# A change to a kernel

A Trainium2 kernel in raw Bass. Each change is traced through the code before it is run; then its result is given, and at the end why.

## The kernel

This version passes the check below. Parts that the changes do not touch are left out, as marked.

~~~python
from contextlib import ExitStack
import concourse.bass as bass
from concourse import mybir
F32 = mybir.dt.float32
F32R = mybir.dt.float32r
BF16 = mybir.dt.bfloat16
I32 = mybir.dt.int32
U16 = mybir.dt.uint16
ALU = mybir.AluOpType
ACT = mybir.ActivationFunctionType
AX = mybir.AxisListType
P = 128
D = 512
DC = D // P
NB_SAMPLES = 64
C = 64
T = NB_SAMPLES * C
BLK = 512
SUB = BLK // P
NBLK = T // BLK
SPB = BLK // C
HID = 4 * D
HC = HID // P
GROUP = 64
E = 8
RANK = 16
NT = T // P
PT = 8
KT = 12
KD = 2
EPS = 1.1920928955078125e-07
SCALE_FLOOR = 1.0011717677116394e-08
UW = 2 * D
UNITS = [u for j in range(HC) for u in ([("up", j), ("down", j // 2)] if j % 2 == 0 else [("up", j)])]
NU = len(UNITS)
def units_of(j):
    return [k for k, u in enumerate(UNITS) if u == ("up", j) or (j % 2 == 0 and u == ("down", j // 2))]
FRONT_AT = {1: ("t0",), 2: ("t1",), 3: ("xa",), 5: ("h0",), 7: ("h1",)}
def names_in_order(first):
    mix = ["mix0", "mix1"]
    if first:
# ... lines 42 to 52 left out
FIRST = names_in_order(True)
REST = names_in_order(False)
TAIL = ["ss", "t0", "t1", "xa", "h0", "h1"]
# ... lines 56 to 67 left out
def build(nc, x, idx7, idx6, cond_w, w_ffn, WcT, AT, Bt, scal, rwT, rb, ewT, eb, out):
    h_dram = nc.dram_tensor("h_scratch", (NT, P, DC, 2, P), F32, kind="Internal").ap()
    lead_dram = nc.dram_tensor("lead_scratch", (NT, P, D), F32, kind="Internal").ap()
    code_dram = nc.dram_tensor("code_scratch", (NT, P, 2 * D), BF16, kind="Internal").ap()
    x1_dram = nc.dram_tensor("x1_scratch", (T, D), F32, kind="Internal").ap()
    root = ExitStack()
    with root:
        def sb(name, shape, dt, ctx=root):
            return ctx.enter_context(nc.sbuf_tensor(name, shape, dt))
        def pb(name, shape, ctx=root, dt=F32):
            return ctx.enter_context(nc.psum_tensor(name, shape, dt))
        def sem(name):
            return root.enter_context(nc.semaphore(name))
        ident = sb("ident", [P, P], F32)
# ... lines 82 to 136 left out
        p2 = ExitStack()
        HO = D // 2
        bias_sb = sb("bias_sb", [P, 2, E, HO], F32, p2)
        wts = sb("wts", [P, 2, 2, D], F32, p2)
        pow_id = sb("pow_id", [P, E, P], BF16, p2)
        one_col = sb("one_col", [P, 1], F32, p2)
        lead_in = sb("lead_in", [P, 2, D], F32, p2)
        code_in = sb("code_in", [P, 2, 2, D], BF16, p2)
        c_ring = sb("c_ring", [P, 4, E], F32, p2)
        p3 = ExitStack()
        eb_sb = sb("eb_sb", [P, E, D], F32, p3)
        acc = sb("acc", [P, 2, D], F32, p3)
# ... lines 149 to 151 left out
        L = sb("L", [P, 2, E, HO], F32, p2)
# ... lines 153 to 156 left out
        m2 = sb("m2", [P, HO], F32, p2)
        lead = sb("lead", [P, 2, D], F32, p2)
        sgn = sb("sgn", [P, 2, E * HO], BF16, p2)
        slot_code = sb("slot_code", [P, 2, 2, D], U16, p2)
        digits = sb("digits", [P, 2, HO], F32, p2)
        plane = [pb(f"plane{s}", [P, 2, HO], p2) for s in range(4)]
        spare = [pb(f"spare{s}", [P, 2, HO], p2) for s in range(2)]
        code = [pb(f"code{s}", [P, 2, HO], p2) for s in range(2)]
        p2.close()
        p3 = ExitStack()
        ex = [pb(f"ex{s}", [P, D], p3) for s in range(E)]
# ... lines 168 to 211 left out
        b_const = sem("b_const")
# ... lines 213 to 215 left out
        evac = sem("evac")
        tour = sem("tour")
        lead_ready = sem("lead_ready")
        spilled = sem("spilled")
        signs = sem("signs")
        code_done = sem("code_done")
        code_read = sem("code_read")
        dec = sem("dec")
        eraw_in = [sem(f"eraw_in{e}") for e in range(E)]
        ehi = sem("ehi")
        elo = sem("elo")
        eb_in = sem("eb_in")
# ... lines 228 to 230 left out
        spill_in = [sem("spill_in0"), sem("spill_in1")]
        summed = sem("summed")
# ... lines 233 to 237 left out
        A_USES = len(FIRST) + (NBLK - 1) * len(REST) + len(TAIL)
        def l1_use(l, name):
            return use(l + 1, name)
        def act_halves(i, k):
            if isinstance(i, int) and i == 0:
                return k
            return 2 + (i - 1) * 6 + k
        def l1_halves(l, k):
            if isinstance(l, int) and l == NBLK - 1:
                return 2 + (NBLK - 1) * 6 + k
            return act_halves(l + 1, 2 + k)
        XB = x.rearrange("(i s p) t -> i p s t", s=SUB, p=P)
        X1B = x1_dram.rearrange("(i s p) t -> i p s t", s=SUB, p=P)
        HB = h_dram.rearrange("(i s) p c v k -> i c v p s k", s=SUB)
        HT = h_dram.rearrange("n p c v k -> n p (c v k)")
        OT = out.rearrange("(n p) d -> n p d", p=P)
        X1T = x1_dram.rearrange("(n p) d -> n p d", p=P)
        RWT = rwT.rearrange("(c p) (e o) -> e p c o", p=P, o=D)
        EWT = ewT.rearrange("(c p) (e o) -> e p c o", p=P, o=D)
        def one(ap, i):
            if isinstance(i, int):
                return ap[i]
            names = " ".join("abcdef"[:len(ap.shape) - 1])
            return ap[bass.ds(i, 1)].rearrange(f"z {names} -> (z a) {names[2:]}"
                                               .replace("(z a)", "(z a)"))
        @block.sync
        def _(sp):
# ... lines 265 to 270 left out
            def load_h(n, u):
                sp.dma_start(hb[:, u, :, :, :].bitcast(F32).rearrange("p c v k -> p (c v k)"), one(HT, n)).then_inc(hb_in[u], 16)
            sp.dma_start(subject_i[:, :], idx7).then_inc(subject_in, 16)
            for k in range(NU):
# ... lines 275 to 277 left out
                if k == 2:
                    sp.dma_start(x_mix[:, :, :], one(XB, 0)).then_inc(xmix_in, 16)
                    sp.dma_start(hid[:, 0, :].rearrange("p (c n) -> p c n", c=DC),
                                 AT.rearrange("(c p) n -> p c n", p=P)).then_inc(raw_small, 16)
# ... lines 282 to 288 left out
            sp.wait_ge(w_lo_ready, 3)
            sp.dma_start(x_res[:, :, :], one(XB, 0)).then_inc(xres_in, 16)
            with sp.Fori(1, NBLK) as i:
                mixed = sp.snap(use(i - 1, "mix1")[0] + 1)
                sp.wait_ge(drained, mixed)
                sp.dma_start(x_mix[:, :, :], one(XB, i)).then_inc(xmix_in, 16)
                gather_mix(i)
            sp.wait_ge(drained, use(NBLK - 1, f"gu{HC - 1}")[0] + 1)
# ... lines 297 to 303 left out
                    load_h(1, 1)
                if e == 5:
                    sp.wait_ge(h_stored, (NBLK - 1) * 128 + 64)
            def spill(n, u):
                sp.dma_start(one(lead_dram, n), lead[:, u, :]).then_inc(spilled, 16)
                sp.dma_start(one(code_dram, n), slot_code[:, u, :, :].bitcast(BF16).rearrange("p a n -> p (a n)")).then_inc(spilled, 16)
            def load_choices(n, u):
                sp.dma_start(lead_in[:, u, :], one(lead_dram, n)).then_inc(spill_in[u], 16)
                sp.dma_start(code_in[:, u, :, :].rearrange("p a n -> p (a n)"), one(code_dram, n)).then_inc(spill_in[u], 16)
            for u in range(2):
                sp.wait_ge(plane_filled, (u + 1) * PT)
                load_h(2 + u, u)
                sp.wait_ge(code_read, (u + 1) * 2)
                spill(u, u)
            sp.wait_ge(spilled, 64)
            load_choices(0, 0)
            load_choices(1, 1)
            with sp.Fori(1, NT // 2 - 1) as m:
                left = [sp.snap(m * (2 * PT) + (u + 1) * PT) for u in range(2)]
                chosen = [sp.snap(m * 4 + (u + 1) * 2) for u in range(2)]
                for u in range(2):
                    sp.wait_ge(plane_filled, left[u])
                    load_h(m * 2 + (2 + u), u)
                    sp.wait_ge(code_read, chosen[u])
                    spill(m * 2 + u, u)
            sp.wait_ge(plane_filled, (NT - 1) * PT)
            load_h(0, 0)
            for b in range(4):
                sp.wait_ge(plane_filled, (NT - 1) * PT + 4 + (b + 1))
                for e in (2 * b, 2 * b + 1):
                    sp.dma_start(eraw[:, e, :, :], EWT[e]).then_inc(eraw_in[e], 16)
                if b == 2:
                    sp.wait_ge(code_read, 2 * (NT - 1))
                    spill(NT - 2, 0)
            load_h(1, 1)
            sp.wait_ge(code_read, 2 * NT)
            sp.dma_start(xin[:, 0, :], X1T[0]).then_inc(x1_in[0], 16)
            sp.dma_start(eb_sb[:, :, :], eb).then_inc(eb_in, 16)
            sp.dma_start(xin[:, 1, :], X1T[1]).then_inc(x1_in[1], 16)
            load_choices(2, 0)
            spill(NT - 1, 1)
            def ahead(n, u, wait):
                if isinstance(n, int) and n == 0:
                    sp.wait_ge(bias_step, 1)
                else:
                    sp.wait_ge(exp_step, wait)
                sp.dma_start(xin[:, u, :], one(X1T, n + 2)).then_inc(x1_in[u], 16)
            def ahead_choices(n, u, wait):
                sp.wait_ge(summed, wait)
                load_choices(n + 3, 1 - u)
            for u in range(2):
                ahead(u, u, u * E + 1)
                ahead_choices(u, u, (u + 2) * E)
            with sp.Fori(1, NT // 2 - 2) as m:
                waits = [[sp.snap(m * (2 * E) + (u * E + k)) for k in (1, 2 * E)] for u in range(2)]
                for u in range(2):
                    ahead(m * 2 + u, u, waits[u][0])
                    ahead_choices(m * 2 + u, u, waits[u][1])
            sp.wait_ge(spilled, 32 * NT)
            for n in range(NT - 4, NT - 2):
                ahead(n, n % 2, n * E + 1)
                if n + 3 < NT:
                    ahead_choices(n, n % 2, (n + 2) * E)
            for u in range(2):
                sp.wait_ge(out_done[u], 16 * (NT // 2))
        @block.gpsimd
        def _(pool):
            nc.gpsimd.iota(adapter_i[:, :], pattern=[[0, 1]], base=0, channel_multiplier=1).then_inc(consts, 1)
            nc.gpsimd.memset(ident[:, :], 0.0).then_inc(ident_ready, 1)
            pool.wait_ge(ident_ready, 1)
            nc.gpsimd.affine_select(out=ident[:, :], in_=ident[:, :], compare_op=ALU.not_equal, fill=1.0,
# ... lines 375 to 377 left out
            def power(i):
                pool.wait_ge(drained, use(i + 1, "ss")[0] + 1)
                if not (isinstance(i, int) and i == 0):
                    pool.wait_ge(x1_ready, i * SUB)
                nc.gpsimd.tensor_tensor(inv[:, :], var[:, :], minus_half[:, :], ALU.pow).then_inc(inv_ready, 1)
# ... lines 383 to 387 left out
        def _(act):
# ... lines 389 to 435 left out
            def adapt(l):
                act.wait_ge(xa_masked, l + 1)
                nc.scalar.activation(xa_hi[:, :], xa[:, :], ACT.Copy).then_inc(xa_hi_ready, 1)
# ... lines 439 to 444 left out
            def send_h(l, u):
                n, s = l1_use(l, f"h{u}")
                act.wait_ge(drained, n + 1)
                for b in range(2):
                    for v in range(2):
                        dst = HB[l, 2 * u + b, v] if isinstance(l, int) else \
                            HB[bass.ds(l, 1), 2 * u + b, v].rearrange("z p s k -> (z p) s k")
                        act.dma_start(dst, ht[:, b, v, :].bitcast(F32).rearrange("p (s k) -> p s k", k=P))\
                            .then_inc(h_stored, 16)
            def store_h(l, u):
                copy_h(l, u)
                send_h(l, u)
            def store_x1(i):
                act.wait_ge(x1_ready, (i + 1) * SUB)
                act.dma_start(one(X1B, i), x_res[:, :, :]).then_inc(x1_stored, 16)
# ... lines 460 to 491 left out
            def split_router(e):
                act.wait_ge(rraw_in[e], 16)
                nc.scalar.activation(rw_hi[:, e, :, :], rraw[:, e, :, :], ACT.Copy).then_inc(rhi, 1)
# ... lines 495 to 507 left out
            send_h(NBLK - 1, 1)
            for e in range(5, E):
                split_router(e)
            act.wait_ge(b_const, 1)
            act.wait_ge(braw_in, 16)
            def seed(s, b):
                nc.scalar.activation(plane[b][:, :, :], bias_sb[:, s, 2 * b:2 * b + 2, :], ACT.Copy).then_inc(seeded, 1)
            def evacuate(n, s, planes=range(4)):
                for b in planes:
                    act.wait_ge(plane_filled, n * PT + (4 * s + b + 1))
                    nc.scalar.activation(L[:, s, 2 * b:2 * b + 2, :], plane[b][:, :, :], ACT.Copy).then_inc(evac, 1)
                    if not (isinstance(n, int) and n == NT - 1 and s == 1):
                        act.wait_ge(evac, n * PT + (4 * s + b + 1))
                        seed(1 - s, b)
            def stand(n, s):
                act.wait_ge(tour, n * (2 * KT) + (s + 1) * KT)
                if not isinstance(n, int) or n * 2 + s > 1:
                    act.wait_ge(code_done, n * 2 + (s - 1))
                flat = L[:, s, :, :].rearrange("p e n -> p (e n)")
                nc.scalar.activation(sgn[:, s, :], flat, ACT.Sign).then_inc(signs, 1)
                act.wait_ge(signs, n * 4 + (2 * s + 1))
                nc.scalar.activation(sgn[:, s, :], sgn[:, s, :], ACT.Relu, scale=255.0, bias=one_col[:, :]).then_inc(signs, 1)
            def router(n, u):
                evacuate(n, 0)
                if not (isinstance(n, int) and n == 0):
                    stand(n - 1, 1)
                evacuate(n, 1)
                stand(n, 0)
            def weigh(n, u, trip):
                act.wait_ge(spill_in[u], trip * 32 + 32)
                if not (isinstance(n, int) and n < 2):
                    act.wait_ge(summed, n * E - E)
                nc.scalar.activation(wts[:, u, 0, :], lead_in[:, u, :], ACT.Sigmoid).then_inc(w_ready, 1)
                nc.scalar.activation(wts[:, u, 1, :], lead_in[:, u, :], ACT.Sigmoid, scale=-1.0).then_inc(w_ready, 1)
            act.wait_ge(drained, A_USES - 1)
            seed(0, 0)
# ... lines 544 to 548 left out
            router(0, 0)
            router(1, 1)
            router(2, 0)
            with act.Fori(1, NT // 2 - 3) as m:
                router(m * 2 + 1, 1)
                router(m * 2 + 2, 0)
            weigh(0, 0, 0)
            weigh(1, 1, 0)
            for n in range(NT - 5, NT - 1):
                router(n, n % 2)
            def split_expert(e):
                act.wait_ge(eraw_in[e], 16)
                nc.scalar.activation(ew_hi[:, e, :, :], eraw[:, e, :, :], ACT.Copy).then_inc(ehi, 1)
# ... lines 562 to 575 left out
            def store(n, u):
                act.wait_ge(exp_step, n * E + E)
                act.dma_start(one(OT, n), res[:, u, :]).then_inc(out_done[u], 16)
            def load_h(n, u):
                act.dma_start(hb[:, u, :, :, :].bitcast(F32).rearrange("p c v k -> p (c v k)"), one(HT, n)).then_inc(hb_in[u], 16)
            def seed_expert(n, e):
                act.wait_ge(exp_step, n * E + (e + 1))
                nc.scalar.activation(ex[e][:, :], eb_sb[:, e, :], ACT.Copy).then_inc(ex_seeded, 1)
# ... lines 584 to 596 left out
        def _(dve):
# ... lines 598 to 666 left out
            def hidden(i, j):
                product(i, j)
                low_and_squares(i, j)
# ... lines 670 to 686 left out
            def adapt(l):
                n, s = l1_use(l, "xa")
                dve.wait_ge(filled, n + 1)
                if isinstance(l, int):
                    m = lmask[:, l * SPB:(l + 1) * SPB]
                else:
                    m = lmask[:, bass.ds(l * SPB, SPB)]
                nc.vector.tensor_tensor(xa[:, :].rearrange("p (b c) -> p b c", c=C),
                                        slot[s % 2][:, 0, :].rearrange("p (b c) -> p b c", c=C),
                                        m.unsqueeze(2).to_broadcast([P, SPB, C]), ALU.mult).then_inc(xa_masked, 1)
                dve.wait_ge(xa_hi_ready, l + 1)
                nc.vector.tensor_tensor(xa_lo[:, :], xa[:, :], xa_hi[:, :].bitcast(F32), ALU.subtract).then_inc(drained, 1)
            def split_h(l, u):
                n, s = l1_use(l, f"h{u}")
                dve.wait_ge(act_half, l1_halves(l, 2 + u) + 1)
                nc.vector.tensor_tensor(ht[:, :, 1, :], slot[s % 2][:, :, :], ht[:, :, 0, :].bitcast(F32),
                                        ALU.subtract).then_inc(drained, 1)
# ... lines 704 to 728 left out
            def split_router(e):
                dve.wait_ge(rhi, e + 1)
                nc.vector.tensor_tensor(rw_lo[:, e, :, :], rraw[:, e, :, :], rw_hi[:, e, :, :].bitcast(F32),
                                        ALU.subtract).then_inc(rlo, 1)
            finish(NBLK - 1)
            turn(NBLK - 1, 0)
            turn(NBLK - 1, 1)
            split_router(0)
            split_router(1)
            adapt(NBLK - 1)
            split_router(2)
            nc.vector.memset(one_col[:, :], 1.0).then_inc(b_const, 1)
            for e in range(E):
                nc.vector.tensor_scalar(pow_id[:, e, :], ident[:, :], float(2 ** (E - e)), None, ALU.mult).then_inc(b_const, 1)
            split_h(NBLK - 1, 0)
            split_router(3)
            split_h(NBLK - 1, 1)
# ... lines 746 to 748 left out
            tt = nc.vector.tensor_tensor
            FIELD = 0x7F800000
            FOLD = 0x7B80
            def highest(chosen):
                nc.vector.tensor_scalar(digits[:, 0, :].bitcast(I32), chosen.bitcast(I32), FIELD, None,
                                        ALU.bitwise_and).then_inc(dec, 1)
            def others(chosen):
                tt(digits[:, 1, :], chosen, digits[:, 0, :], ALU.subtract).then_inc(dec, 1)
            def keep(u, s):
                upper = digits[:, :, :].bitcast(U16).rearrange("p a (n b) -> p a n b", b=2)[:, :, :, 1]
                nc.vector.tensor_scalar(slot_code[:, u, :, s * HO:(s + 1) * HO], upper, FOLD, None,
                                        ALU.bitwise_and).then_inc(code_read, 1)
            def half(n, s, u, decode=True):
                cnt = [0]
                def step(ins):
                    ins.then_inc(tour, 1)
                    cnt[0] += 1
                def after(k):
                    dve.wait_ge(tour, n * (2 * KT) + (s * KT + k))
                ps = 1 - s
                pu = u if s == 1 else 1 - u
                do = slice(ps * HO, (ps + 1) * HO)
                chosen = code[ps][:, 0, :]
                def before(k):
                    return n * (2 * KD) + ((s - 1) * KD + k)
                dve.wait_ge(evac, n * PT + 4 * (s + 1))
                step(tt(top4[:, :, :], L[:, s, 0:4, :], L[:, s, 4:8, :], ALU.max))
                step(tt(low4[:, :, :], L[:, s, 0:4, :], L[:, s, 4:8, :], ALU.min))
                after(1)
                step(tt(top2[:, :, :], top4[:, 0:2, :], top4[:, 2:4, :], ALU.max))
                after(2)
                step(tt(low4[:, 0:2, :], low4[:, 0:2, :], low4[:, 2:4, :], ALU.max))
                step(tt(top4[:, 0:2, :], top4[:, 0:2, :], top4[:, 2:4, :], ALU.min))
                after(3)
                step(tt(m1[:, :], top2[:, 0, :], top2[:, 1, :], ALU.max))
                after(5)
                step(tt(low4[:, 0:2, :], low4[:, 0:2, :], top4[:, 0:2, :], ALU.max))
                step(tt(m2[:, :], top2[:, 0, :], top2[:, 1, :], ALU.min))
                after(7)
                step(tt(low4[:, 0, :], low4[:, 0, :], low4[:, 1, :], ALU.max))
                if decode:
                    dve.wait_ge(code_done, n * 2 + s)
                    highest(chosen)
                after(9)
                step(tt(m2[:, :], m2[:, :], low4[:, 0, :], ALU.max))
                if decode:
                    dve.wait_ge(dec, before(1))
                    others(chosen)
                after(10)
                step(tt(L[:, s, 0:4, :], L[:, s, 0:4, :], m2[:, :].unsqueeze(1).to_broadcast([P, 4, HO]), ALU.subtract))
                step(tt(L[:, s, 4:8, :], L[:, s, 4:8, :], m2[:, :].unsqueeze(1).to_broadcast([P, 4, HO]), ALU.subtract))
                assert cnt[0] == KT
                if s == 0 and not (isinstance(n, int) and n < 2):
                    dve.wait_ge(spilled, n * 32 - 32)
                tt(lead[:, u, s * HO:(s + 1) * HO], m1[:, :], m2[:, :], ALU.subtract).then_inc(lead_ready, 1)
                if decode:
                    if s == 1 and not (isinstance(n, int) and n < 2):
                        dve.wait_ge(spilled, n * 32 - 32)
                    dve.wait_ge(dec, before(KD))
                    dve.wait_ge(lead_ready, n * 2 + (s + 1))
                    keep(pu, ps)
            def decode_last():
                k = (2 * NT - 1) * KD
                dve.wait_ge(code_done, 2 * NT)
                highest(code[1][:, 0, :])
                dve.wait_ge(dec, k + 1)
                others(code[1][:, 0, :])
                dve.wait_ge(dec, k + 2)
                keep(1, 1)
            def router(n, u):
                half(n, 0, u)
                half(n, 1, u)
            def total(n, e, k):
                if e == 0:
                    dve.wait_ge(w_ready, n * 2 + 2)
                if not (isinstance(n, int) and n == 0 and e == 0):
                    dve.wait_ge(summed, n * E + e)
                nc.vector.scalar_tensor_tensor(
                    lead_in[:, k % 2, :].bitcast(BF16).rearrange("p (a n) -> p a n", a=2), code_in[:, k % 2, :, :], float(2 ** (E - e)), wts[:, k % 2, :, :],
                    ALU.is_equal, ALU.mult, accum_out=c_ring[:, k, e:e + 1]).then_inc(summed, 1)
            half(0, 0, 0, decode=False)
            half(0, 1, 0)
            router(1, 1)
            router(2, 0)
            with dve.Fori(1, NT // 2 - 3) as m:
                router(m * 2 + 1, 1)
                router(m * 2 + 2, 0)
            sums = [(n, e) for n in range(2) for e in range(E)]
            for n in range(NT - 5, NT):
                for s in range(2 if n < NT - 1 else 1):
                    half(n, s, n % 2)
                    for t, e in sums[:2]:
                        total(t, e, t)
                    del sums[:2]
            def split_expert(e):
                dve.wait_ge(ehi, e + 1)
                nc.vector.tensor_tensor(ew_lo[:, e, :, :], eraw[:, e, :, :], ew_hi[:, e, :, :].bitcast(F32),
                                        ALU.subtract).then_inc(elo, 1)
            for e in range(3):
                split_expert(e)
            half(NT - 1, 1, 1)
            split_expert(3)
            split_expert(4)
            decode_last()
            for e in range(5, E):
                split_expert(e)
            def bias(n, e, k, trip):
                u = k % 2
                if e == 0:
                    dve.wait_ge(x1_in[u], trip * 16)
                    dve.wait_ge(summed, n * E + E)
                else:
                    dve.wait_ge(bias_step, n * E + e)
                nc.vector.scalar_tensor_tensor(acc[:, u, :], eb_sb[:, e, :], c_ring[:, k, e:e + 1],
                                               (xin if e == 0 else acc)[:, u, :], ALU.mult, ALU.add).then_inc(bias_step, 1)
            def expert(n, e, k, trip):
                u = k % 2
                base = acc
                if e != 0:
                    dve.wait_ge(exp_step, n * E + e)
                elif isinstance(n, int) and n == 0:
                    dve.wait_ge(bias_step, E)
                else:
                    dve.wait_ge(x1_in[u], (trip + 1) * 16)
                    dve.wait_ge(summed, n * E + E)
                    base = xin
                dve.wait_ge(ex_filled, n * E + (e + 1))
                if e == E - 1 and not (isinstance(n, int) and n < 2):
                    dve.wait_ge(out_done[u], trip * 16)
                nc.vector.scalar_tensor_tensor((res if e == E - 1 else acc)[:, u, :], ex[e][:, :], c_ring[:, k, e:e + 1],
                                               base[:, u, :], ALU.mult, ALU.add).then_inc(exp_step, 1)
            def tile(n, k, pair):
                for e in range(E):
                    expert(n, e, k, pair)
                    if not isinstance(n, int) or n + 2 < NT:
                        total(n + 2, e, (k + 2) % 4)
            dve.wait_ge(eb_in, 16)
            for e in range(E):
                bias(0, e, 0, 1)
# ... lines 888 to 895 left out
        def _(pe):
            mm = nc.tensor.matmul
            def take(n):
                if not (isinstance(n, int) and n < 2):
                    pe.wait_ge(drained, n - 1)
            def mix(i):
                pe.wait_ge(xmix_in, (i + 1) * 16)
                pe.wait_ge(mixw_in, (i + 1) * (16 * SPB))
                for u in range(2):
                    n, s = use(i, f"mix{u}")
                    take(n)
                    for b in range(2):
                        c = 2 * u + b
                        for k in range(SUB):
                            last = mm(slot[s % 2][:, b, k * P:(k + 1) * P], x_mix[:, k, c * P:(c + 1) * P], mixw[:, k, :],
                                      start=True, stop=True)
                    last.then_inc(filled, 1)
            def quant(k):
                n, s = use(0, f"q{k}")
                take(n)
                pe.wait_ge(q_in, 2 * k + 1)
                for b in range(2):
                    last = mm(slot[s % 2][:, b, :], group_mean[:, :], q_mag[:, k % 3, b * D:(b + 1) * D], start=True, stop=True)
                last.then_inc(filled, 1)
# ... lines 920 to 959 left out
            def adapt(l):
                n, s = l1_use(l, "xa")
                take(n)
                pe.wait_ge(drained, l1_use(l, "t1")[0] + 1)
                prods = [(w, y, c) for c in range(DC) for w, y in ((a_hi, x1t_hi), (a_hi, x1t_lo), (a_lo, x1t_hi))]
                for q, (w, y, c) in enumerate(prods):
                    last = mm(slot[s % 2][:, 0, :], w[:, c, :], y[:, c, :], start=(q == 0), stop=(q == len(prods) - 1))
                last.then_inc(filled, 1)
            def linear(l, u):
                n, s = l1_use(l, f"h{u}")
                take(n)
                for b in range(2):
                    o = slice((2 * u + b) * P, (2 * u + b + 1) * P)
                    q = 0
                    for c in range(DC):
                        for w, y in ((wc_hi, x1t_hi), (wc_hi, x1t_lo), (wc_lo, x1t_hi)):
                            mm(slot[s % 2][:, b, :], w[:, c, o], y[:, c, :], start=(q == 0), stop=False)
                            q += 1
                    if u == 0 and b == 0:
                        pe.wait_ge(drained, l1_use(l, "xa")[0] + 1)
                    mm(slot[s % 2][:, b, :], b_hi[:, o], xa_hi[:, :], start=False, stop=False)
                    mm(slot[s % 2][:, b, :], b_hi[:, o], xa_lo[:, :], start=False, stop=False)
                    last = mm(slot[s % 2][:, b, :], b_lo[:, o], xa_hi[:, :], start=False, stop=True)
                last.then_inc(filled, 1)
# ... lines 984 to 986 left out
            mix(0)
            pe.wait_ge(ident_ready, 2)
            for j in range(HC):
                gu(0, j)
# ... lines 991 to 1015 left out
            linear(NBLK - 1, 0)
            linear(NBLK - 1, 1)
            pe.wait_ge(drained, A_USES - 1)
            pe.wait_ge(b_const, 1 + E)
            def codes(n, s):
                pe.wait_ge(signs, n * 4 + (2 * s + 2))
                if not (isinstance(n, int) and n == 0):
                    pe.wait_ge(code_read, n * 2 + (s - 1))
                for e in range(E):
                    last = mm(code[s][:, 0, :], pow_id[:, e, :], sgn[:, s, e * HO:(e + 1) * HO],
                              start=(e == 0), stop=(e == E - 1))
                last.then_inc(code_done, 1)
            def router(n, u, trip, first=False):
                for s in range(2):
                    o = slice(s * HO, (s + 1) * HO)
                    for b in range(4):
                        if s == 0 and b == 0:
                            pe.wait_ge(hb_in[u], trip * 16 + 16)
                        if first and s == 0:
                            pe.wait_ge(rlo, 2 * b + 2)
                        pe.wait_ge(seeded, n * PT + (4 * s + b + 1))
                        w = slice(2 * b, 2 * b + 2)
                        for c in range(DC):
                            mm(plane[b][:, :, :], hb[:, u, c, 0, :], rw_hi[:, w, c, o], start=False, stop=False,
                               skip_group_check=True)
                            mm(plane[b][:, :, :], hb[:, u, c, 1, :], rw_hi[:, w, c, o], start=False, stop=False,
                               skip_group_check=True)
                            last = mm(plane[b][:, :, :], hb[:, u, c, 0, :], rw_lo[:, w, c, o], start=False, stop=True,
                                      skip_group_check=True)
                        last.then_inc(plane_filled, 1)
                        if b == 1 and not first:
                            codes(n - 1, s)
            router(0, 0, 0, first=True)
            router(1, 1, 0)
            router(2, 0, 1)
# ... lines 1051 to 1054 left out
            def experts(m, u, first=False):
                pe.wait_ge(hb_in[u], (m + NT // 2) * 16 + 16)
                for e in range(E):
                    if first:
                        if e < 4:
                            pe.wait_ge(evac, NT * PT - 3 + e)
                        if e == 2:
                            codes(NT - 1, 0)
                        if e == 5:
                            codes(NT - 1, 1)
                        pe.wait_ge(elo, e + 1)
                        if e == 6:
                            pe.wait_ge(code_read, 2 * NT)
                    else:
                        pe.wait_ge(ex_seeded, m * (2 * E) + (u * E - E + e + 1))
                    for c in range(DC):
                        mm(ex[e][:, :], hb[:, u, c, 0, :], ew_hi[:, e, c, :], start=(first and c == 0), stop=False,
# ... lines 1072 to 1074 left out
                        last = mm(ex[e][:, :], hb[:, u, c, 0, :], ew_lo[:, e, c, :], start=False, stop=(c == DC - 1),
                                  skip_group_check=True)
                    last.then_inc(ex_filled, 1)
            experts(0, 0, first=True)
            experts(0, 1)
# ... lines 1080 to 1082 left out
def kernel(**inputs):
# ... lines 1084 to 1106 left out
    for name, a in laid_out.items():
        a = np.ascontiguousarray(a)
        arrays[f"in_{name}"] = a
        args.append(nc.dram_tensor(f"in_{name}", a.shape, mybir.dt.from_np(a.dtype), kind="ExternalInput").ap())
    args.append(nc.dram_tensor("out_0", (T, D), F32, kind="ExternalOutput").ap())
# ... lines 1112 to 1115 left out
~~~

## The check

Each version is built for the chip and then run in the instruction-level simulator with its race detector on. The run must end, and the outputs must be finite and agree with the reference within bounds. A version can fail by a data race, a semaphore race, a deadlock, NaN or inf, wrong values, a read of memory that it has not written, or a refusal by the build. The simulator fills memory that was never written with NaN and refuses most reads of bytes that still belong to an earlier tile.

## Change 1, to the kernel above

~~~diff
--- before.py
+++ after.py
@@ -31,6 +31,7 @@
 EPS = 1.1920928955078125e-07
 SCALE_FLOOR = 1.0011717677116394e-08
 UW = 2 * D
+STEP = [128.0, 32.0, 8.0, 2.0]
 UNITS = [u for j in range(HC) for u in ([("up", j), ("down", j // 2)] if j % 2 == 0 else [("up", j)])]
 NU = len(UNITS)
 def units_of(j):
@@ -68,7 +69,7 @@
 def build(nc, x, idx7, idx6, cond_w, w_ffn, WcT, AT, Bt, scal, rwT, rb, ewT, eb, out):
     h_dram = nc.dram_tensor("h_scratch", (NT, P, DC, 2, P), F32, kind="Internal").ap()
     lead_dram = nc.dram_tensor("lead_scratch", (NT, P, D), F32, kind="Internal").ap()
-    code_dram = nc.dram_tensor("code_scratch", (NT, P, 2 * D), BF16, kind="Internal").ap()
+    code_dram = nc.dram_tensor("code_scratch", (NT, P, 4 * D), BF16, kind="Internal").ap()
     x1_dram = nc.dram_tensor("x1_scratch", (T, D), F32, kind="Internal").ap()
     root = ExitStack()
     with root:
@@ -138,10 +139,11 @@
         HO = D // 2
         bias_sb = sb("bias_sb", [P, 2, E, HO], F32, p2)
         wts = sb("wts", [P, 2, 2, D], F32, p2)
-        pow_id = sb("pow_id", [P, E, P], BF16, p2)
-        one_col = sb("one_col", [P, 1], F32, p2)
+        step_col = sb("step_col", [P, 4], F32, p2)
         lead_in = sb("lead_in", [P, 2, D], F32, p2)
         code_in = sb("code_in", [P, 2, 2, D], BF16, p2)
+        half_in = sb("half_in", [P, 2, 4, HO], U16, p2)
+        digits = sb("digits", [P, 2, D], F32, p2)
         c_ring = sb("c_ring", [P, 4, E], F32, p2)
         p3 = ExitStack()
         eb_sb = sb("eb_sb", [P, E, D], F32, p3)
@@ -157,11 +159,8 @@
         m2 = sb("m2", [P, HO], F32, p2)
         lead = sb("lead", [P, 2, D], F32, p2)
         sgn = sb("sgn", [P, 2, E * HO], BF16, p2)
-        slot_code = sb("slot_code", [P, 2, 2, D], U16, p2)
-        digits = sb("digits", [P, 2, HO], F32, p2)
+        half_code = sb("half_code", [P, 2, 4, HO], U16, p2)
         plane = [pb(f"plane{s}", [P, 2, HO], p2) for s in range(4)]
-        spare = [pb(f"spare{s}", [P, 2, HO], p2) for s in range(2)]
-        code = [pb(f"code{s}", [P, 2, HO], p2) for s in range(2)]
         p2.close()
         p3 = ExitStack()
         ex = [pb(f"ex{s}", [P, D], p3) for s in range(E)]
@@ -216,11 +215,14 @@
         evac = sem("evac")
         tour = sem("tour")
         lead_ready = sem("lead_ready")
-        spilled = sem("spilled")
+        lead_out = [sem("lead_out0"), sem("lead_out1")]
+        half_out = [sem("half_out0"), sem("half_out1")]
         signs = sem("signs")
-        code_done = sem("code_done")
-        code_read = sem("code_read")
+        placed = sem("placed")
+        joined = sem("joined")
+        half_in_done = sem("half_in_done")
         dec = sem("dec")
+        decoded = sem("decoded")
         eraw_in = [sem(f"eraw_in{e}") for e in range(E)]
         ehi = sem("ehi")
         elo = sem("elo")
@@ -304,66 +306,89 @@
                     load_h(1, 1)
                 if e == 5:
                     sp.wait_ge(h_stored, (NBLK - 1) * 128 + 64)
-            def spill(n, u):
-                sp.dma_start(one(lead_dram, n), lead[:, u, :]).then_inc(spilled, 16)
-                sp.dma_start(one(code_dram, n), slot_code[:, u, :, :].bitcast(BF16).rearrange("p a n -> p (a n)")).then_inc(spilled, 16)
-            def load_choices(n, u):
+            def spill_lead(n, u):
+                sp.dma_start(one(lead_dram, n), lead[:, u, :]).then_inc(lead_out[u], 16)
+            def spill_half(n, s):
+                sp.dma_start(one(code_dram, n)[:, s * (2 * D):(s + 1) * (2 * D)],
+                             half_code[:, s, :, :].bitcast(BF16).rearrange("p q n -> p (q n)")).then_inc(half_out[s], 16)
+            def load_lead(n, u):
                 sp.dma_start(lead_in[:, u, :], one(lead_dram, n)).then_inc(spill_in[u], 16)
-                sp.dma_start(code_in[:, u, :, :].rearrange("p a n -> p (a n)"), one(code_dram, n)).then_inc(spill_in[u], 16)
+            def load_halves(n):
+                sp.dma_start(half_in[:, :, :, :].bitcast(BF16).rearrange("p s q n -> p (s q n)"), one(code_dram, n)).then_inc(half_in_done, 16)
+            def spill(n, u, first, both, second):
+                sp.wait_ge(joined, first)
+                spill_half(n, 0)
+                sp.wait_ge(lead_ready, both)
+                spill_lead(n, u)
+                sp.wait_ge(joined, second)
+                spill_half(n, 1)
             for u in range(2):
                 sp.wait_ge(plane_filled, (u + 1) * PT)
                 load_h(2 + u, u)
-                sp.wait_ge(code_read, (u + 1) * 2)
-                spill(u, u)
-            sp.wait_ge(spilled, 64)
-            load_choices(0, 0)
-            load_choices(1, 1)
-            with sp.Fori(1, NT // 2 - 1) as m:
+                spill(u, u, 2 * u + 1, 2 * u + 2, 2 * u + 2)
+            for u in range(2):
+                sp.wait_ge(lead_out[u], 16)
+                load_lead(u, u)
+            for s in range(2):
+                sp.wait_ge(half_out[s], 32)
+            load_halves(0)
+            def tiles(m):
                 left = [sp.snap(m * (2 * PT) + (u + 1) * PT) for u in range(2)]
-                chosen = [sp.snap(m * 4 + (u + 1) * 2) for u in range(2)]
+                marks = [[sp.snap(m * 4 + (2 * u + k)) for k in (1, 2, 2)] for u in range(2)]
                 for u in range(2):
                     sp.wait_ge(plane_filled, left[u])
                     load_h(m * 2 + (2 + u), u)
-                    sp.wait_ge(code_read, chosen[u])
-                    spill(m * 2 + u, u)
+                    spill(m * 2 + u, u, *marks[u])
+            with sp.Fori(1, NT // 2 - 3) as m:
+                tiles(m)
+            sp.wait_ge(decoded, 1)
+            load_halves(1)
+            with sp.Fori(NT // 2 - 3, NT // 2 - 1) as m:
+                tiles(m)
             sp.wait_ge(plane_filled, (NT - 1) * PT)
             load_h(0, 0)
             for b in range(4):
                 sp.wait_ge(plane_filled, (NT - 1) * PT + 4 + (b + 1))
                 for e in (2 * b, 2 * b + 1):
                     sp.dma_start(eraw[:, e, :, :], EWT[e]).then_inc(eraw_in[e], 16)
-                if b == 2:
-                    sp.wait_ge(code_read, 2 * (NT - 1))
-                    spill(NT - 2, 0)
+                if b == 0:
+                    spill(NT - 2, 0, 2 * NT - 3, 2 * NT - 2, 2 * NT - 2)
             load_h(1, 1)
-            sp.wait_ge(code_read, 2 * NT)
+            sp.wait_ge(joined, 2 * NT)
             sp.dma_start(xin[:, 0, :], X1T[0]).then_inc(x1_in[0], 16)
             sp.dma_start(eb_sb[:, :, :], eb).then_inc(eb_in, 16)
             sp.dma_start(xin[:, 1, :], X1T[1]).then_inc(x1_in[1], 16)
-            load_choices(2, 0)
-            spill(NT - 1, 1)
+            load_lead(2, 0)
+            sp.wait_ge(decoded, 2)
+            load_halves(2)
+            spill(NT - 1, 1, 2 * NT - 1, 2 * NT, 2 * NT)
             def ahead(n, u, wait):
                 if isinstance(n, int) and n == 0:
                     sp.wait_ge(bias_step, 1)
                 else:
                     sp.wait_ge(exp_step, wait)
                 sp.dma_start(xin[:, u, :], one(X1T, n + 2)).then_inc(x1_in[u], 16)
-            def ahead_choices(n, u, wait):
+            def ahead_choices(n, u, wait, ready):
+                sp.wait_ge(decoded, ready)
+                load_halves(n + 3)
                 sp.wait_ge(summed, wait)
-                load_choices(n + 3, 1 - u)
+                load_lead(n + 3, 1 - u)
             for u in range(2):
                 ahead(u, u, u * E + 1)
-                ahead_choices(u, u, (u + 2) * E)
+                ahead_choices(u, u, (u + 2) * E, u + 3)
             with sp.Fori(1, NT // 2 - 2) as m:
                 waits = [[sp.snap(m * (2 * E) + (u * E + k)) for k in (1, 2 * E)] for u in range(2)]
+                ready = [sp.snap(m * 2 + (u + 3)) for u in range(2)]
                 for u in range(2):
                     ahead(m * 2 + u, u, waits[u][0])
-                    ahead_choices(m * 2 + u, u, waits[u][1])
-            sp.wait_ge(spilled, 32 * NT)
+                    ahead_choices(m * 2 + u, u, waits[u][1], ready[u])
+            for u in range(2):
+                sp.wait_ge(lead_out[u], 16 * (NT // 2))
+                sp.wait_ge(half_out[u], 16 * NT)
             for n in range(NT - 4, NT - 2):
                 ahead(n, n % 2, n * E + 1)
                 if n + 3 < NT:
-                    ahead_choices(n, n % 2, (n + 2) * E)
+                    ahead_choices(n, n % 2, (n + 2) * E, n + 3)
             for u in range(2):
                 sp.wait_ge(out_done[u], 16 * (NT // 2))
         @block.gpsimd
@@ -508,7 +533,7 @@
             send_h(NBLK - 1, 1)
             for e in range(5, E):
                 split_router(e)
-            act.wait_ge(b_const, 1)
+            act.wait_ge(b_const, 4)
             act.wait_ge(braw_in, 16)
             def seed(s, b):
                 nc.scalar.activation(plane[b][:, :, :], bias_sb[:, s, 2 * b:2 * b + 2, :], ACT.Copy).then_inc(seeded, 1)
@@ -522,11 +547,14 @@
             def stand(n, s):
                 act.wait_ge(tour, n * (2 * KT) + (s + 1) * KT)
                 if not isinstance(n, int) or n * 2 + s > 1:
-                    act.wait_ge(code_done, n * 2 + (s - 1))
+                    act.wait_ge(joined, n * 2 + (s - 1))
                 flat = L[:, s, :, :].rearrange("p e n -> p (e n)")
                 nc.scalar.activation(sgn[:, s, :], flat, ACT.Sign).then_inc(signs, 1)
-                act.wait_ge(signs, n * 4 + (2 * s + 1))
-                nc.scalar.activation(sgn[:, s, :], sgn[:, s, :], ACT.Relu, scale=255.0, bias=one_col[:, :]).then_inc(signs, 1)
+                act.wait_ge(signs, n * 2 + (s + 1))
+                for q in range(4):
+                    at = slice(2 * q * HO, (2 * q + 2) * HO)
+                    nc.scalar.activation(sgn[:, s, at].bitcast(U16), sgn[:, s, at], ACT.Relu,
+                                         scale=255.0 * STEP[q], bias=step_col[:, q:q + 1]).then_inc(placed, 1)
             def router(n, u):
                 evacuate(n, 0)
                 if not (isinstance(n, int) and n == 0):
@@ -534,7 +562,7 @@
                 evacuate(n, 1)
                 stand(n, 0)
             def weigh(n, u, trip):
-                act.wait_ge(spill_in[u], trip * 32 + 32)
+                act.wait_ge(spill_in[u], trip * 16 + 16)
                 if not (isinstance(n, int) and n < 2):
                     act.wait_ge(summed, n * E - E)
                 nc.scalar.activation(wts[:, u, 0, :], lead_in[:, u, :], ACT.Sigmoid).then_inc(w_ready, 1)
@@ -549,12 +577,12 @@
             router(0, 0)
             router(1, 1)
             router(2, 0)
-            with act.Fori(1, NT // 2 - 3) as m:
+            with act.Fori(1, NT // 2 - 5) as m:
                 router(m * 2 + 1, 1)
                 router(m * 2 + 2, 0)
             weigh(0, 0, 0)
             weigh(1, 1, 0)
-            for n in range(NT - 5, NT - 1):
+            for n in range(NT - 9, NT - 1):
                 router(n, n % 2)
             def split_expert(e):
                 act.wait_ge(eraw_in[e], 16)
@@ -737,9 +765,8 @@
             split_router(1)
             adapt(NBLK - 1)
             split_router(2)
-            nc.vector.memset(one_col[:, :], 1.0).then_inc(b_const, 1)
-            for e in range(E):
-                nc.vector.tensor_scalar(pow_id[:, e, :], ident[:, :], float(2 ** (E - e)), None, ALU.mult).then_inc(b_const, 1)
+            for q in range(4):
+                nc.vector.memset(step_col[:, q:q + 1], STEP[q]).then_inc(b_const, 1)
             split_h(NBLK - 1, 0)
             split_router(3)
             split_h(NBLK - 1, 1)
@@ -749,28 +776,37 @@
             tt = nc.vector.tensor_tensor
             FIELD = 0x7F800000
             FOLD = 0x7B80
-            def highest(chosen):
-                nc.vector.tensor_scalar(digits[:, 0, :].bitcast(I32), chosen.bitcast(I32), FIELD, None,
+            def join(n, s):
+                dve.wait_ge(placed, n * 8 + 4 * (s + 1))
+                if not (isinstance(n, int) and n == 0):
+                    dve.wait_ge(half_out[s], n * 16)
+                bits = sgn[:, s, :].bitcast(U16).rearrange("p (e n) -> p e n", e=E)
+                tt(half_code[:, s, :, :], bits[:, 0:4, :], bits[:, 4:8, :], ALU.bitwise_or).then_inc(joined, 1)
+            def decode(n, k):
+                u = k % 2
+                dve.wait_ge(half_in_done, n * 16 + 16)
+                tt(half_in[:, :, 0:2, :], half_in[:, :, 0:2, :], half_in[:, :, 2:4, :], ALU.bitwise_or).then_inc(dec, 1)
+                dve.wait_ge(dec, n * 4 + 1)
+                nc.vector.scalar_tensor_tensor(digits[:, 1, :].rearrange("p (s n) -> p s n", s=2), half_in[:, :, 0, :], 2.0,
+                                               half_in[:, :, 1, :], ALU.mult, ALU.add).then_inc(dec, 1)
+                dve.wait_ge(dec, n * 4 + 2)
+                nc.vector.tensor_scalar(digits[:, 0, :].bitcast(I32), digits[:, 1, :].bitcast(I32), FIELD, None,
                                         ALU.bitwise_and).then_inc(dec, 1)
-            def others(chosen):
-                tt(digits[:, 1, :], chosen, digits[:, 0, :], ALU.subtract).then_inc(dec, 1)
-            def keep(u, s):
+                dve.wait_ge(dec, n * 4 + 3)
+                tt(digits[:, 1, :], digits[:, 1, :], digits[:, 0, :], ALU.subtract).then_inc(dec, 1)
+                dve.wait_ge(dec, n * 4 + 4)
+                if not (isinstance(n, int) and n < 2):
+                    dve.wait_ge(summed, n * E - E)
                 upper = digits[:, :, :].bitcast(U16).rearrange("p a (n b) -> p a n b", b=2)[:, :, :, 1]
-                nc.vector.tensor_scalar(slot_code[:, u, :, s * HO:(s + 1) * HO], upper, FOLD, None,
-                                        ALU.bitwise_and).then_inc(code_read, 1)
-            def half(n, s, u, decode=True):
+                nc.vector.tensor_scalar(code_in[:, u, :, :].bitcast(U16), upper, FOLD, None,
+                                        ALU.bitwise_and).then_inc(decoded, 1)
+            def half(n, s, u, trip, joins=True):
                 cnt = [0]
                 def step(ins):
                     ins.then_inc(tour, 1)
                     cnt[0] += 1
                 def after(k):
                     dve.wait_ge(tour, n * (2 * KT) + (s * KT + k))
-                ps = 1 - s
-                pu = u if s == 1 else 1 - u
-                do = slice(ps * HO, (ps + 1) * HO)
-                chosen = code[ps][:, 0, :]
-                def before(k):
-                    return n * (2 * KD) + ((s - 1) * KD + k)
                 dve.wait_ge(evac, n * PT + 4 * (s + 1))
                 step(tt(top4[:, :, :], L[:, s, 0:4, :], L[:, s, 4:8, :], ALU.max))
                 step(tt(low4[:, :, :], L[:, s, 0:4, :], L[:, s, 4:8, :], ALU.min))
@@ -786,70 +822,58 @@
                 step(tt(m2[:, :], top2[:, 0, :], top2[:, 1, :], ALU.min))
                 after(7)
                 step(tt(low4[:, 0, :], low4[:, 0, :], low4[:, 1, :], ALU.max))
-                if decode:
-                    dve.wait_ge(code_done, n * 2 + s)
-                    highest(chosen)
                 after(9)
                 step(tt(m2[:, :], m2[:, :], low4[:, 0, :], ALU.max))
-                if decode:
-                    dve.wait_ge(dec, before(1))
-                    others(chosen)
+                if joins:
+                    join(n if s else n - 1, 1 - s)
                 after(10)
                 step(tt(L[:, s, 0:4, :], L[:, s, 0:4, :], m2[:, :].unsqueeze(1).to_broadcast([P, 4, HO]), ALU.subtract))
                 step(tt(L[:, s, 4:8, :], L[:, s, 4:8, :], m2[:, :].unsqueeze(1).to_broadcast([P, 4, HO]), ALU.subtract))
                 assert cnt[0] == KT
                 if s == 0 and not (isinstance(n, int) and n < 2):
-                    dve.wait_ge(spilled, n * 32 - 32)
+                    dve.wait_ge(lead_out[u], trip * 16)
                 tt(lead[:, u, s * HO:(s + 1) * HO], m1[:, :], m2[:, :], ALU.subtract).then_inc(lead_ready, 1)
-                if decode:
-                    if s == 1 and not (isinstance(n, int) and n < 2):
-                        dve.wait_ge(spilled, n * 32 - 32)
-                    dve.wait_ge(dec, before(KD))
-                    dve.wait_ge(lead_ready, n * 2 + (s + 1))
-                    keep(pu, ps)
-            def decode_last():
-                k = (2 * NT - 1) * KD
-                dve.wait_ge(code_done, 2 * NT)
-                highest(code[1][:, 0, :])
-                dve.wait_ge(dec, k + 1)
-                others(code[1][:, 0, :])
-                dve.wait_ge(dec, k + 2)
-                keep(1, 1)
-            def router(n, u):
-                half(n, 0, u)
-                half(n, 1, u)
+            def router(n, u, trip):
+                half(n, 0, u, trip)
+                half(n, 1, u, trip)
             def total(n, e, k):
                 if e == 0:
                     dve.wait_ge(w_ready, n * 2 + 2)
+                    dve.wait_ge(decoded, n + 1)
                 if not (isinstance(n, int) and n == 0 and e == 0):
                     dve.wait_ge(summed, n * E + e)
                 nc.vector.scalar_tensor_tensor(
                     lead_in[:, k % 2, :].bitcast(BF16).rearrange("p (a n) -> p a n", a=2), code_in[:, k % 2, :, :], float(2 ** (E - e)), wts[:, k % 2, :, :],
                     ALU.is_equal, ALU.mult, accum_out=c_ring[:, k, e:e + 1]).then_inc(summed, 1)
-            half(0, 0, 0, decode=False)
-            half(0, 1, 0)
-            router(1, 1)
-            router(2, 0)
-            with dve.Fori(1, NT // 2 - 3) as m:
-                router(m * 2 + 1, 1)
-                router(m * 2 + 2, 0)
-            sums = [(n, e) for n in range(2) for e in range(E)]
-            for n in range(NT - 5, NT):
+            half(0, 0, 0, 0, joins=False)
+            half(0, 1, 0, 0)
+            router(1, 1, 0)
+            router(2, 0, 1)
+            with dve.Fori(1, NT // 2 - 5) as m:
+                router(m * 2 + 1, 1, m)
+                router(m * 2 + 2, 0, m + 1)
+            early = [(n, e) for n in range(2) for e in [None] + list(range(E))]
+            for n in range(NT - 9, NT):
                 for s in range(2 if n < NT - 1 else 1):
-                    half(n, s, n % 2)
-                    for t, e in sums[:2]:
-                        total(t, e, t)
-                    del sums[:2]
+                    half(n, s, n % 2, n // 2)
+                    if early:
+                        t, e = early.pop(0)
+                        if e is None:
+                            decode(t, t)
+                        else:
+                            total(t, e, t)
+            for t, e in early:
+                total(t, e, t)
             def split_expert(e):
                 dve.wait_ge(ehi, e + 1)
                 nc.vector.tensor_tensor(ew_lo[:, e, :, :], eraw[:, e, :, :], ew_hi[:, e, :, :].bitcast(F32),
                                         ALU.subtract).then_inc(elo, 1)
             for e in range(3):
                 split_expert(e)
-            half(NT - 1, 1, 1)
+            half(NT - 1, 1, 1, NT // 2 - 1)
             split_expert(3)
             split_expert(4)
-            decode_last()
+            join(NT - 1, 1)
             for e in range(5, E):
                 split_expert(e)
             def bias(n, e, k, trip):
@@ -881,6 +905,8 @@
                 for e in range(E):
                     expert(n, e, k, pair)
                     if not isinstance(n, int) or n + 2 < NT:
+                        if e == 0:
+                            decode(n + 2, (k + 2) % 4)
                         total(n + 2, e, (k + 2) % 4)
             dve.wait_ge(eb_in, 16)
             for e in range(E):
@@ -1016,15 +1042,6 @@
             linear(NBLK - 1, 0)
             linear(NBLK - 1, 1)
             pe.wait_ge(drained, A_USES - 1)
-            pe.wait_ge(b_const, 1 + E)
-            def codes(n, s):
-                pe.wait_ge(signs, n * 4 + (2 * s + 2))
-                if not (isinstance(n, int) and n == 0):
-                    pe.wait_ge(code_read, n * 2 + (s - 1))
-                for e in range(E):
-                    last = mm(code[s][:, 0, :], pow_id[:, e, :], sgn[:, s, e * HO:(e + 1) * HO],
-                              start=(e == 0), stop=(e == E - 1))
-                last.then_inc(code_done, 1)
             def router(n, u, trip, first=False):
                 for s in range(2):
                     o = slice(s * HO, (s + 1) * HO)
@@ -1043,8 +1060,6 @@
                             last = mm(plane[b][:, :, :], hb[:, u, c, 0, :], rw_lo[:, w, c, o], start=False, stop=True,
                                       skip_group_check=True)
                         last.then_inc(plane_filled, 1)
-                        if b == 1 and not first:
-                            codes(n - 1, s)
             router(0, 0, 0, first=True)
             router(1, 1, 0)
             router(2, 0, 1)
@@ -1058,13 +1073,7 @@
                     if first:
                         if e < 4:
                             pe.wait_ge(evac, NT * PT - 3 + e)
-                        if e == 2:
-                            codes(NT - 1, 0)
-                        if e == 5:
-                            codes(NT - 1, 1)
                         pe.wait_ge(elo, e + 1)
-                        if e == 6:
-                            pe.wait_ge(code_read, 2 * NT)
                     else:
                         pe.wait_ge(ex_seeded, m * (2 * E) + (u * E - E + e + 1))
                     for c in range(DC):
~~~

### Trace

1. The diff, hunk by hunk.
- `STEP` is added; `code_dram` widens from 2*D to 4*D.
- SBUF: `pow_id` and `one_col` go; `step_col`, `half_in` (4 KiB) and a 4 KiB long-lived `digits` come. `half_code` replaces `slot_code`, and the short-lived `digits` goes.
- PSUM: `spare` and `code` go.
- Semaphores: `lead_out`, `half_out`, `placed`, `joined`, `half_in_done` and `decoded` replace `spilled`, `code_done` and `code_read`.
- SP: lead and code spill and load separately, and `spill(NT - 2, ...)` moves to `b == 0`.
- ACT: `stand` writes U16 bits; the `weigh(0..1)` calls come earlier; `spill_in` counts by 16.
- DVE: `join` and `decode` replace `highest`, `others` and `keep`; `early` replaces `sums`.
- PE: `codes` and its waits go.

2. Arithmetic. Sign gives 1, 0 or -1. For q=0, Relu of 32640·v+128 gives 32768, 128 or 0, which fits U16; q=3 gives 512, 2 or 0. `join` ORs experts 0..3 with 4..7, so row 0 holds e0 (128) and e4 (8), and row 2 holds e2 (32) and e6 (2). `decode` ORs rows 0:2 with 2:4, then forms 2·row0+row1: e0 256, e1 128, e2 64, down to e7 2. That is 2^(8-e), with the leader at 2^(16-e). The leader's exponent field is 136..143, and clearing 0x0400 leaves 128..135, again 2^(8-e); the second choice has that bit clear already. `total` compares with `2 ** (E - e)`. The sum is below 2^24, so fp32 is exact. Values agree.

3. Operands. The OR reads and writes U16 SBUF. The in-place form has identical addresses, so the overlap hazard the Trainium skill describes for shifted single-source copies does not apply. `half_in[:, :, 0:2, :]` has free dims 2,2,256, whose last two merge to 512. `scalar_tensor_tensor` takes two U16 inputs and writes F32. ScalarE writes U16 to SBUF, not PSUM. `step_col[:, q:q+1]` is [P,1] F32, and `act.wait_ge(b_const, 4)` covers all four memsets.

4. Does `stand` overwrite `sgn` too soon? It waits `joined >= 2n+s-1`; tile n-1's join of side s is number 2(n-1)+s+1 = 2n+s-1. `signs` now counts once per stand, so `n*2+s+1` is right. Four `placed` per stand gives `n*8+4*(s+1)`: n=0,s=0 is 4, n=31,s=1 is 256. Closed.

5. Does `join` overwrite `half_code` while it spills? It waits `half_out[s] >= n*16`, and exactly n spills of that side have been issued by then. Tile 0 skips it. Closed by count.

6. Lead buffers: `half(n,0)` waits `lead_out[u] >= trip*16`. Tile 2 has trip 1 (16); loop m=10 gives tile 21 trip 10 and tile 22 trip 11; tile 31 has trip 15. Each equals the number of earlier tiles on that u.

7. First loads on SP. `load_lead(u,u)` waits 16, one spill. `load_halves(0)` waits 32 on both sides, so tiles 0 and 1 are in DRAM; that also serves `load_halves(1)`. `load_halves(2)` follows `joined >= 64`, and `join(31,s)` waited for `half_out[s] >= 496`, covering tiles 0..30. Tile 31's load follows the waits on 512. Code loads are ordered.

8. Lead 30 is loaded at n=27, before the wait on `lead_out[0] >= 256`. Is it ordered? No wait on `lead_out[0]` covers that spill ahead of the load, but `join(31,1)` waits `half_out[1] >= 496`, the count of `spill_half(30, 1)`, a later DMA of the same SP queue over the same 128 partitions, and SP waits `joined >= 64`; the Trainium skill says an increment lands only after every earlier write of its SDMA engine. The earlier version also loads tile 30 in that loop ahead of `spilled >= 1024`; its DVE waits reach only 960. The checker accepted it there.

9. Single `half_in`. `load_halves(n+3)` waits `decoded >= n+3`, meaning decode(n+2) ended; its last instruction follows `dec >= 4n'+4`, so all `half_in` reads are finished. `code_in[u]` is guarded by `summed >= n*E-E`, all totals of tile n-2. `total` at e=0 waits `decoded >= n+1`. Closed.

10. Schedule and deadlock. ACT and DVE loops both end at tile 22 (m=10). `early` has 18 entries; halves 23..31 give 17 slots, so `total(1,7)` runs after the loop. decode(0) follows half(23,0) with `load_halves(0)` long issued. SP waits `decoded >= 1` after spilling tile 25, which needs half(26,0), beyond decode(0). decode(1) follows half(27,1), index 9. half(27,1) needs `half_out[0] >= 432`, which SP issues after `load_halves(1)`. No cycle.

11. Spill 30 at `b == 0` waits joined 61, lead_ready 62, joined 62. The last comes from half(31,0), which needs evacuation of tile 31 side 0 and `stand(30, 1)`. Expert weights 2..7 load only after it. Could ACT need them first? ACT's order is in lines 562 to 575, left out, so this cannot be decided. On DVE, half(31,0) precedes every `split_expert`, so the visible side does not cycle.

12. Steady tail. Tile n runs expert(n,0), decode(n+2), total(n+2,0). `load_halves(n+2)` was issued in `ahead_choices(n-1)` after decode(n+1); for n=0 it is issued before the spill of tile 31. `load_lead(n+3)` waits `summed >= (n+2)*E`, the totals of tile n+1 that write `lead_in[1-u]`. `weigh` now waits `trip*16+16`, one load per trip. Consistent.

13. The removed `lead_ready` wait on DVE. The lead subtract of (31,1) reads `m1` and `m2`, and those bytes may lie under `xin`, which SP loads after `joined >= 64`. `join(31,1)` is a later DVE instruction, and the Trainium skill calls VectorE strict FIFO. The check also passes `after(1)` with two tour increments in flight, which holds only if DVE completes in order. So the subtract precedes that join. The next half's `m1` write comes behind `after(3)`, a wait on `tour` increments of DVE instructions issued after that read.

14. PSUM. `plane` keeps four banks; banks 4..7 have no router-phase user now, so dropping `code_read` before expert 6 loses no reader. `ex[0..3]` keep their `evac` waits. `elo` still orders PE behind earlier DVE reads.

15. Layout. Long-lived bytes change by -2048-4+16+4096+4096, about +6 KiB; the router chain nets about +4 KiB after the 2 KiB `digits` goes. The total and the first-phase buffers beneath are in left-out lines. `step_col` sits inside old `pow_id` bytes, which DVE wrote at the same point.

16. Forecast: no certain fault on the printed lines. Residuals are space, the shifted overlay and ACT's hidden tail order. The riskiest new access is the single-buffered `half_in` reload, closed by `sp.wait_ge(decoded, ready)`. A pass is expected.

Verdict before the run: it passes the check (chance of passing: 76 in 100).

### Result

The version passed the check. It also gave the right result on a Trainium2 chip.

## Why change 1 passed

A near version deadlocked:

~~~text
DeadlockException: Deadlock detected!
simulate(): machine quiescent with 41 timeline(s) still parked — deadlock:
  core 0 I-1914: parked on SemWait { wait: SyncWait { sync_type: semaphore, id: 151, ant_name: Some("tour"), wait_mode: sem_ge_imm, wait_value: Some(684), wait_reg: None }, receive_overhead_ns: 4 }
  core 0 I-3629: parked on SemWait { wait: SyncWait { sync_type: semaphore, id: 160, ant_name: Some("half_in_done"), wait_mode: sem_ge_imm, wait_value: Some(32), wait_reg: None }, receive_overhead_ns: 7 }
[cut]
~~~

From that version to this one:

~~~diff
--- before.py
+++ after.py
@@ -333,5 +333,5 @@
                 sp.wait_ge(half_out[s], 32)
             load_halves(0)
-            with sp.Fori(1, NT // 2 - 1) as m:
+            def tiles(m):
                 left = [sp.snap(m * (2 * PT) + (u + 1) * PT) for u in range(2)]
                 marks = [[sp.snap(m * 4 + (2 * u + k)) for k in (1, 2, 2)] for u in range(2)]
@@ -340,4 +340,10 @@
                     load_h(m * 2 + (2 + u), u)
                     spill(m * 2 + u, u, *marks[u])
+            with sp.Fori(1, NT // 2 - 3) as m:
+                tiles(m)
+            sp.wait_ge(decoded, 1)
+            load_halves(1)
+            with sp.Fori(NT // 2 - 3, NT // 2 - 1) as m:
+                tiles(m)
             sp.wait_ge(plane_filled, (NT - 1) * PT)
             load_h(0, 0)
~~~

The place most likely to break is the hand-off through the single `half_in` buffer. On DVE, `early.pop(0)` runs `decode(0, 0)` after half(23,0) and, at index 9, `decode(1, 1)` after half(27,1). The latter waits `half_in_done` >= 1*16+16 = 32, so a second load must be issued while SP is still spilling tiles.

The near version lacks that load: its single loop spills tiles 2..29 and never calls `load_halves(1)`. The next visible load, `load_halves(2)`, waits `decoded` >= 2, which needs decode(1). I-3629 parked on `half_in_done` 32 matches that wait. I-1914, on `tour` 684 = 28*24+12, matches ACT's `stand(28, 0)`: half(28,0) lies behind the parked decode, so `tour` stays at 672.

The passing version splits the loop. After tiles 2..25 it runs `sp.wait_ge(decoded, 1)` and `load_halves(1)`. Decode(0) needs only `load_halves(0)` and DVE work up to half(23,0). Spilling tile 25 needs `joined` 52, given in half(26,0), ahead of decode(1). Half(27,1) needs `half_out[0]` 432, that is tile 26's spill, which SP issues after `load_halves(1)`. No cycle forms.

The deciding rule comes from code and message: a queue parked on a count that only its own later work leads to never advances.

The trace in hindsight. Step 10 decided it: it placed decode(1) after half(27,1) and found SP's `decoded` wait met by decode(0). It traced the inserted wait, though not the case of the load's absence. Step 11 rested on lines 562 to 575, step 13 on an unseen layout ("may lie under"), step 15 on left-out sizes. The pass settles, for the checker, space, the overlay and ACT's tail order. Step 8's lead 30 load stands ahead of the wait on `lead_out[0]` in both versions, ordered by the later `half_out[1]` count of the same SP queue.

To carry over. When a change puts a single-buffered load behind a consumer's semaphore, list each consumer trip with the load that feeds it, and check that the loading queue issues it without waiting on work queued behind that consumer.
